# Recommender forward pass with embedding gather, pairwise products and an MLP head

A Trainium2 kernel in raw Bass, and a series of changes to it. Each change is traced through the code, then its result is given.

The kernel scores 2048 samples in eight passes of 256, each cut into eight 32-sample units. The GPSIMD queue gathers embedding rows into two `rows` halves; the tensor, scalar and vector engines normalise each row group through a Gram product, project it, and form the products of each sample's items in PSUM. The scalar engine copies those products into `pairs`, the sync queue re-lays them by DMA into `packed`, and the output layers run one and two passes later. Each engine runs its own program, and counting semaphores such as `gram_prod`, `rows_low`, `pairs_done` and `repacked` order every hand-over.

## The inputs

The reference program's inputs, by name, type and shape:

~~~text
r_dense_t: float32 [2048, 256]
ids: int32 [2048, 26]
tbl_0: float32 [12500, 64]
tbl_1: float32 [12500, 64]
tbl_2: float32 [1000, 64]
tbl_3: float32 [1250, 64]
tbl_4: float32 [12500, 64]
tbl_5: float32 [125000, 64]
tbl_6: float32 [1000, 64]
tbl_7: float32 [1250, 64]
tbl_8: float32 [12500, 64]
tbl_9: float32 [1000, 64]
tbl_10: float32 [12500, 64]
tbl_11: float32 [12500, 64]
tbl_12: float32 [1250, 64]
tbl_13: float32 [125000, 64]
tbl_14: float32 [125000, 64]
tbl_15: float32 [12500, 64]
tbl_16: float32 [12500, 64]
tbl_17: float32 [1000, 64]
tbl_18: float32 [1000, 64]
tbl_19: float32 [1000, 64]
tbl_20: float32 [1250, 64]
tbl_21: float32 [1000, 64]
tbl_22: float32 [1250, 64]
tbl_23: float32 [1250, 64]
tbl_24: float32 [1000, 64]
tbl_25: float32 [1000, 64]
W_top1: float32 [768, 512]
b_top1: float32 [512]
W_top2: float32 [512, 256]
b_top2: float32 [256]
W_top3: float32 [256, 1]
L0_rec_Wd: float32 [128, 256]
L0_rec_gd: float32 [128]
L0_rec_bd: float32 [128]
L0_rec_Ws: float32 [128, 64]
L0_rec_gs: float32 [128]
L0_rec_bs: float32 [128]
L0_rec_Wsi: float32 [32, 26]
L0_rec_gsi: float32 [32]
L0_rec_bsi: float32 [32]
L0_rec_Wl: float32 [512, 528]
L0_rec_gl: float32 [512]
L0_rec_bl: float32 [512]
~~~

## The kernel

This version passes the check below. Parts that the changes do not touch are left out, as marked.

~~~python
from contextlib import ExitStack
import concourse.bass as bass
from concourse import mybir
BATCH = 2048
N_SPARSE = 26
D_SPARSE = 64
D_DENSE = 256
E_DIM = 128
PROJ = 32
N_FLAT = 528
MAXD = 512
DIMS_IN_USE = 384
H1, H2 = 512, 256
EPS = 1e-05
P = 128
BLK = 128
BLOCKS = BATCH // BLK
TILES = BLK * N_SPARSE // P
CHUNK = 64
CHUNK_TILES = CHUNK * N_SPARSE // P
UNIT = 32
UNITS = BLK // UNIT
BANK_B = 512 // PROJ
SPAN = -(-(P + N_SPARSE - 1) // N_SPARSE)
GROUPS = [(0, 8), (8, 14), (14, 20), (20, 26)]
ITEMS = PROJ + 2
GSLOTS = UNIT // 4
STEPS = 5
LAST = STEPS - 1
STRIPS = [(1, 0, 4, 0, 0), (5, 4, 4, 0, 31), (9, 8, 4, 0, 58), (13, 12, 4, 0, 81), (17, 16, 4, 0, 100),
          (21, 20, 4, 0, 115)]
STRIPS += [(25, 24 + n, 1, LAST, 65 + 7 * n) for n in range(4)] + [(29, 28 + n, 1, LAST, 97 + 3 * n) for n in range(4)]
ROW_SUM, ROW_ONE = 64, 96
BODY = 2 * BLK
PASSES = BATCH // BODY
SLOTS = BODY // UNIT
O_CH = MAXD // P
Z_CH = DIMS_IN_USE // P
D_CH = D_DENSE // P
X_CHUNK = 512
X_CHUNKS = BATCH // X_CHUNK
H2_CH = H2 // P
PACK_DMAS = len(STRIPS) + 2
def tile_first(t):
    return t * P // N_SPARSE
def tile_last(t):
    return (t * P + P - 1) // N_SPARSE
def build_program(nc, table, ids, dense, size_c, base_c, eye, mask13, sel_p, sel_q,
                  wst2, gs_b, bs_b, wdt, gd_c, bd_c, wsi13, wl, ga, gb, bsi_c, bsi_p, bsi_q, bs_pick,
                  gl_c, bl_c, w1, b1_c, w2, b2_c, w3, spill, out):
    fp32 = mybir.dt.float32
    f32r = mybir.dt.float32r
    i32 = mybir.dt.int32
    ALU = mybir.AluOpType
    ACT = mybir.ActivationFunctionType
    AX = mybir.AxisListType.X
    with ExitStack() as ctx:
        def sb(name, shape, dt=fp32):
            return ctx.enter_context(nc.sbuf_tensor(name, shape, dt))
        def ps(name, shape):
            return ctx.enter_context(nc.psum_tensor(name, shape, fp32))
        def sem(name):
            return ctx.enter_context(nc.semaphore(name))
# ... lines 64 to 137 left out
        ga_sb = sb("ga_sb", [P, STEPS])
        gb_sb = sb("gb_sb", [P, STEPS])
        fac = sb("fac", [P, STEPS])
        bc_sb = sb("bc_sb", [P, 1])
        bp_sb = sb("bp_sb", [P, STEPS])
        bq_sb = sb("bq_sb", [P, STEPS])
        sel_mem = sb("sel_mem", [P, 4, STEPS, PROJ])
        selp_sb, selq_sb, sel_a, sel_b = [sel_mem[:, n] for n in range(4)]
        cs_sb = lines
        o_mem = sb("o_mem", [P, 2, BODY])
        o_std, o_inv = o_mem[:, 0], o_mem[:, 1]
        x_rows = o_mem[:].rearrange("p h n -> p (h n)")
        head_mem = sb("head_mem", [P, (O_CH + Z_CH + 4 + H2_CH) * BODY])
# ... lines 151 to 212 left out
        y_stdd = sem("y_stdd")
        y_invd = sem("y_invd")
        x_put = sem("x_put")
        items_done = sem("items_done")
        z_done = sem("z_done")
        pairs_done = sem("pairs_done")
        spilled = sem("spilled")
        repacked = sem("repacked")
        packed_high = sem("packed_high")
        packed_low = sem("packed_low")
        sum_put = sem("sum_put")
        o_done = sem("o_done")
        o_squared = sem("o_squared")
# ... lines 226 to 235 left out
        stored = sem("stored")
        def wait(eng, s, value):
            if not isinstance(value, int) or value > 0:
                eng.wait_ge(s, value)
        block = ctx.enter_context(nc.Block())
        def passes(eng, body):
            body(0, 0)
            body(1, 1)
            with eng.Fori(1, PASSES // 2 - 1) as n:
                body(2 * n, 0)
                body(2 * n + 1, 1)
            body(PASSES - 2, 0)
            body(PASSES - 1, 1)
        def at_end(i):
            return isinstance(i, int) and i == PASSES - 1
        def at_start(i):
            return isinstance(i, int) and i == 0
        x_slots = {0: 1, 3: 2, 8: 3}
        halves = [slice(0, STEPS // 2), slice(STEPS // 2, STEPS)]
        def prepares(i):
            return isinstance(i, int) and i < 2
        def place(c):
            return 2 * (c % 2) + c // 2
        def head_slots(i, per_slot, s):
            for back, step in per_slot.get(s, ()):
                j = i - back
                if not isinstance(j, int) or 0 <= j < PASSES:
                    step(j)
        @block.sync
        def _(sp):
            def load(s, dst, src):
                sp.dma_start(dst, src).then_inc(s, 16)
# ... lines 268 to 294 left out
            load(w_in[5], b2_sb[:], b2_c)
            load(w_in[5], w3_sb[:], w3)
            for c in range(1, X_CHUNKS):
                sp.wait_ge(x_pe, c)
                load(dense_in[c], x_dense, dense[:, :, c * X_CHUNK:(c + 1) * X_CHUNK])
            def repack(i, par):
                if at_start(i):
                    sp.wait_ge(x_pe, X_CHUNKS)
                sp.wait_ge(pairs_done, 8 * i + 8)
                load(head_in[par], dense_sb[par], dense[:, :, bass.ds(i * BODY, BODY)])
                wait(sp, packed_low, 3 * i)
                for j in range(4):
                    sp.dma_start(spill[par, :, :, 64 * j:64 * j + 64].rearrange("q p n -> p q n"),
                                 pairs[par][32 * j:32 * j + 32]).then_inc(spilled, 16)
                sp.wait_ge(spilled, 64 * i + 64)
                for p0, q0, nq, step0, row0 in STRIPS:
                    sp.dma_start(packed[row0:row0 + PROJ - p0, step0:step0 + nq, :],
                                 spill[par, 1 + q0:1 + q0 + nq, p0:PROJ].rearrange("q p n -> p q n")
                                 ).then_inc(repacked, 16)
                for row0, q in ((0, 0), (PROJ, ITEMS - 1)):
                    sp.dma_start(packed[row0:row0 + PROJ, LAST, :], spill[par, q]).then_inc(repacked, 16)
            sp.wait_ge(zeroed, 8)
            passes(sp, repack)
            sp.wait_ge(yo_copied, PASSES)
            sp.dma_start(out, y_out[:]).then_inc(stored, 16)
            sp.wait_ge(stored, 16)
        @block.gpsimd
        def _(pool):
            def gather(i, h):
                wait(pool, rows_scaled, 8 * i + 4 * h - 4)
                pool.tensor_copy(idx[h][:], idx_all[:, bass.ds((2 * i + h) * TILES, TILES)]).then_inc(idx_copied, 1)
                pool.wait_ge(idx_copied, 2 * i + h + 1)
                pool.nop(nofuse=True)
                for v, (lo, hi) in enumerate(GROUPS):
                    for t in range(lo, hi):
                        pool.indirect_dma_start(
                            rows[h][:, t, :], None, table,
                            bass.IndirectOffsetOnAxis(ap=idx[h][:, t:t + 1], axis=0)).then_inc(gathered[h][v], 16)
            pool.wait_ge(ids_ready, 7)
            gather(0, 0)
# ... lines 335 to 339 left out
        def _(pe):
            def transposes(q, k_par, v):
                lo, hi = GROUPS[v]
                n = (hi - lo) // 2
                wait(pe, gram_prod, q)
                for m in range(n):
                    src = rows[k_par][:, lo + 2 * m:lo + 2 * m + 2, :].rearrange("p a d -> p (a d)")
                    ins = nc.tensor.transpose(front_ps[:, m * P:(m + 1) * P], src, eye_sb[:])
                ins.then_inc(turned, 1)
            def gram_mm(q, v):
                lo, hi = GROUPS[v]
                pe.wait_ge(turned_sb, q + 1)
                for m in range((hi - lo) // 2):
                    ins = nc.tensor.matmul(front_ps[:, m * P:(m + 1) * P], rows_t[:, m * P:(m + 1) * P], gram[:],
                                           start=True, stop=True)
                ins.then_inc(gram_done, 1)
            def u_mm(u, v):
                pe.wait_ge(rows_low, u + 1)
                wait(pe, u_low, u)
                ch, w = v // 2, v % 2
                for x in range(UNIT // BANK_B):
                    b0 = w * UNIT + x * BANK_B
                    fresh = True
                    for t in range(CHUNK_TILES):
                        lo, hi = max(tile_first(t), b0), min(tile_last(t) + 1, b0 + BANK_B)
                        if lo >= hi:
                            continue
                        both = rows_s[:, ch * CHUNK_TILES + t, :, :].rearrange("p a d -> p (a d)")
                        for part in (pat_h, pat_l):
                            ins = nc.tensor.matmul(
                                u_ps[:, x, (lo - b0) * PROJ:(hi - b0) * PROJ], both,
                                part[:, t, lo - tile_first(t):hi - tile_first(t), :].rearrange("p s q -> p (s q)"),
                                start=fresh, stop=True, skip_group_check=True)
                            fresh = False
                ins.then_inc(u_done, 1)
            def y_mm(u, par):
                pe.wait_ge(u_low, u + 1)
                wait(pe, items_done, u)
                for x in range(UNIT // BANK_B):
                    cut = slice(x * BANK_B, (x + 1) * BANK_B)
                    high = u_h[par][:, cut, :].rearrange("p b q -> p (b q)")
                    low = u_l[par][:, cut, :].rearrange("p b q -> p (b q)")
                    nc.tensor.matmul(y_ps[:, x, :], ws_h[:], high, start=True, stop=False)
                    nc.tensor.matmul(y_ps[:, x, :], ws_l[:], high, start=False, stop=False)
                    ins = nc.tensor.matmul(y_ps[:, x, :], ws_b[:], low, start=False, stop=True)
                ins.then_inc(y_done, 1)
            def z_mm(u, par):
                pe.wait_ge(items_done, u + 1)
                pe.wait_ge(x_put, u + 1)
                wait(pe, pairs_done, u)
                for g in range(GSLOTS):
                    for j in range(4):
                        t = items[par][:, j * GSLOTS + g, :]
                        ins = nc.tensor.matmul(z_ps[32 * j:32 * j + 32, g * ITEMS:(g + 1) * ITEMS],
                                               t[:, 1:1 + PROJ], t, start=True, stop=True)
                ins.then_inc(z_done, 1)
# ... lines 396 to 409 left out
            def ov_mm(i):
                pe.wait_ge(o_squared, O_CH * (i + 1))
                for c in range(O_CH):
                    ins = nc.tensor.matmul(head_ps[:, place(Z_CH), :], ones_sb[:], o_sq[:, c, :],
                                           start=(c == 0), stop=(c == O_CH - 1))
                ins.then_inc(ov_done, 1)
# ... lines 416 to 451 left out
            def x_turn(c):
                pe.wait_ge(x_nrm, c + 1)
                for b in range(X_CHUNK // P):
                    ins = nc.tensor.transpose(x_back[:, b * P:(b + 1) * P], x_rows[:, b * P:(b + 1) * P], eye_sb[:])
                ins.then_inc(x_turned, 1)
            def x_sum_mm(c):
                pe.wait_ge(x_done, c + 1)
                nc.tensor.matmul(x_proj[64:65, :], ones_sb[:, 0:1], x_t[:, c * X_CHUNK:(c + 1) * X_CHUNK],
                                 start=True, stop=True).then_inc(xs_pe, 1)
            def head_early(par):
                return {0: [(2, ov_mm)],
                        2: [(2, lambda j: h1_mm(j, par, 0))], 3: [(2, lambda j: h1_mm(j, par, 2))],
                        4: [(2, lambda j: h2_mm(j, 0))], 5: [(2, yo_mm)],
                        6: [(1, lambda j: o_mm(j, 1))], 7: [(1, lambda j: o_mm(j, 3))]}
            def head_late(par):
                return {2: [(2, lambda j: h1_mm(j, par, 1))], 3: [(2, lambda j: h1_mm(j, par, 3))],
                        4: [(2, lambda j: h2_mm(j, 1))],
                        5: [(1, lambda j: o_mm(j, 0))], 6: [(1, lambda j: o_mm(j, 2))], 7: [(1, lambda j: o_mm(j, 4))]}
            def prepare_slot(t):
                wide = [head_ps[32:64, 0:2, :], head_ps[64:65, 2:4, :], head_ps[96:97, 0:2, :]]
                coef, x_coef, const = [t.rearrange("p a n -> p (a n)") for t in wide]
                if t in x_slots:
                    x_mm(x_slots[t])
                elif t - 1 in x_slots:
                    x_turn(x_slots[t - 1])
                elif t - 2 in x_slots:
                    x_sum_mm(x_slots[t - 2])
                if t == 6:
                    pe.wait_ge(wl_prep, 5)
                    pe.wait_ge(xs_done, 3)
                    for st in range(STEPS):
                        ins = nc.tensor.matmul(coef, sel_b[:, st, :], wl_sb[:, st, :],
                                               start=(st == 0), stop=(st == LAST))
                    ins.then_inc(wl_pe, 1)
                    nc.tensor.matmul(x_coef, bc_sb[0:32, :], wl_sb[0:32, LAST, :],
                                     start=True, stop=True).then_inc(wl_pe, 1)
                elif t == 7:
                    pe.wait_ge(wl_prep, 6)
                    nc.tensor.matmul(const, bc_sb[32:64, :], cs_sb[32:64, 0:MAXD],
                                     start=True, stop=True).then_inc(wl_pe, 1)
                elif t == 11:
                    pe.wait_ge(w_in[4], 4 * 16)
                    pe.wait_ge(xs_done, X_CHUNKS)
                    for c in range(4):
                        for m in range(Z_CH):
                            ins = nc.tensor.matmul(head_ps[:, 0, c:c + 1], w1_sb[:, m, c * P:(c + 1) * P],
                                                   bl_sb[:, m:m + 1], start=(m == 0), stop=(m == Z_CH - 1))
                    ins.then_inc(wl_pe, 1)
            def body(i, par):
                for s in range(SLOTS):
                    u = 8 * i + s
                    ahead = not (at_end(i) and s >= 5)
                    y_mm(u, s % 2)
                    if not (at_end(i) and s == SLOTS - 1):
                        u_mm(u + 1, (s + 1) % 4)
                    if ahead:
                        v, h = (s + 3) % 4, (s + 3) // 4
                        pe.wait_ge(gathered[h % 2][v], (i + 1 + h // 2) * 16 * (GROUPS[v][1] - GROUPS[v][0]))
                        transposes(u + 3, h % 2, v)
                    head_slots(i, head_early(par), s)
                    if prepares(i):
                        prepare_slot(u)
                    if ahead:
                        gram_mm(u + 3, v)
                    head_slots(i, head_late(par), s)
                    z_mm(u, s % 2)
            pe.wait_ge(w_in[1], 4 * 16)
            pe.wait_ge(zeroed, 8)
            pe.wait_ge(prep, 2)
            nc.tensor.transpose(y_ps[:, 0, 0:P], ws2[:], eye_sb[:]).then_inc(prep_pe, 1)
# ... lines 522 to 530 left out
            for v in range(3):
                pe.wait_ge(gathered[0][v], 16 * (GROUPS[v][1] - GROUPS[v][0]))
                transposes(v, 0, v)
                gram_mm(v, v)
            pe.wait_ge(prep_act, 4)
            pe.wait_ge(prep, 19)
            u_mm(0, 0)
            passes(pe, body)
            for i, par in ((PASSES, 0), (PASSES + 1, 1)):
                for s in range(SLOTS):
                    head_slots(i, head_early(par), s)
                    head_slots(i, head_late(par), s)
        @block.scalar
        def _(act):
            def turn_copy(q, v):
                n = (GROUPS[v][1] - GROUPS[v][0]) // 2 * P
                act.wait_ge(turned, q + 1)
                wait(act, gram_done, q)
                nc.scalar.activation(rows_t[:, 0:n], front_ps[:, 0:n], ACT.Copy).then_inc(turned_sb, 1)
            def row_std_f(q, v):
                n = GROUPS[v][1] - GROUPS[v][0]
                act.wait_ge(gram_sum, q + 1)
                wait(act, row_invd, q)
                nc.scalar.activation(row_std[:, 0:n], row_var[:, 0:n], ACT.Sqrt, bias=eps_sb[:],
                                     scale=1.0 / E_DIM).then_inc(row_stdd, 1)
            def rows_high_f(q, v):
                lo, hi = GROUPS[v]
                act.wait_ge(rows_scaled, q + 1)
                wait(act, u_done, q - (2 if v < 3 else 3))
                nc.scalar.activation(rows_s[:, lo:hi, 0, :], rows_f[:, 0:hi - lo, :],
                                     ACT.Copy).then_inc(rows_high, 1)
            def u_high_f(u, par):
                act.wait_ge(u_done, u + 1)
                wait(act, y_done, u - 1)
                nc.scalar.activation(u_h[par][:].rearrange("p b q -> p (b q)"),
                                     u_ps[:].rearrange("p a n -> p (a n)"), ACT.Copy).then_inc(u_high, 1)
            def put_x(u, par, i, h, v):
                wait(act, z_done, u - 1)
                src = x_t[:, bass.ds(i * BODY, BODY)].rearrange("p (j h v g) -> p h v j g", j=4, h=2, v=4)[:, h, v]
                nc.scalar.activation(items[par][:, :, 0].rearrange("p (j g) -> p j g", j=4), src,
                                     ACT.Copy).then_inc(x_put, 1)
            def y_square(u):
                act.wait_ge(y_done, u + 1)
                wait(act, y_summed, u)
                nc.scalar.activation(y_sq[:].rearrange("p b q -> p (b q)"),
                                     y_ps[:].rearrange("p a n -> p (a n)"), ACT.Square).then_inc(y_squared, 1)
            def y_std_f(u):
                act.wait_ge(y_summed, u + 1)
                wait(act, y_invd, u)
                nc.scalar.activation(y_std[:], y_sum[:], ACT.Sqrt, bias=eps_sb[:],
                                     scale=1.0 / PROJ).then_inc(y_stdd, 1)
            def z_copy(u, par, s):
                act.wait_ge(z_done, u + 1)
                nc.scalar.activation(
                    pairs[par][:, :, s * GSLOTS:(s + 1) * GSLOTS].rearrange("p q g -> p g q"),
                    z_ps[:, 0:GSLOTS * ITEMS].rearrange("p (g q) -> p g q", q=ITEMS),
                    ACT.Copy).then_inc(pairs_done, 1)
            def sum_put_f(i):
                nc.scalar.activation(packed[ROW_SUM:ROW_SUM + 1, LAST, :],
                                     x_sum[:, bass.ds(i * BODY, BODY)], ACT.Copy).then_inc(sum_put, 1)
# ... lines 591 to 596 left out
            def o_square(i, c):
                act.wait_ge(o_done, O_CH * i + c + 1)
                nc.scalar.activation(o_sq[:, c, :], head_ps[:, place(c), :], ACT.Square).then_inc(o_squared, 1)
            def o_std_f(i):
                act.wait_ge(ov_done, i + 1)
                nc.scalar.activation(o_std, head_ps[:, place(Z_CH), :], ACT.Sqrt, bias=eps_sb[:],
                                     scale=1.0 / MAXD).then_inc(o_stdd, 1)
            def h1_act(i, c):
                act.wait_ge(h1_done, 4 * i + c + 1)
                nc.scalar.activation(h1_sb[:, c, :], head_ps[:, place(c), :], ACT.Relu, bias=b1f[:, c:c + 1]).then_inc(h1_relu, 1)
            def h2_act(i):
                act.wait_ge(h2_done, H2_CH * (i + 1))
                for c in range(H2_CH):
                    ins = nc.scalar.activation(h2_sb[:, c, :], head_ps[:, place(c), :], ACT.Relu, bias=b2_sb[:, c:c + 1])
                ins.then_inc(h2_relu, 1)
            def yo_copy(i):
                act.wait_ge(yo_done, i + 1)
                nc.scalar.activation(y_out[:, bass.ds(i * BODY, BODY)], head_ps[0:1, 2, :],
                                     ACT.Copy).then_inc(yo_copied, 1)
            head_early = {0: [(2, lambda j: o_square(j, 3))], 1: [(1, sum_put_f)], 3: [(2, lambda j: h1_act(j, 1))],
                          4: [(2, lambda j: h1_act(j, 3)), (1, lambda j: packed_high_f(j, 1))], 5: [(2, h2_act)],
# ... lines 618 to 622 left out
            def prepare_slot(t):
                if t in x_slots:
                    x_square(x_slots[t])
                elif t - 1 in x_slots:
                    x_copy(x_slots[t - 1])
                elif t - 2 in x_slots:
                    x_sum_copy(x_slots[t - 2])
                if t in (8, 9):
                    act.wait_ge(wl_prep, 10)
                    nc.scalar.activation(wl_h[:, halves[t - 8], :], wl_sb[:, halves[t - 8], :],
                                         ACT.Copy).then_inc(wl_act, 1)
            def body(i, par):
                for s in range(SLOTS):
                    u = 8 * i + s
                    split = not (at_end(i) and s >= 6)
                    head_slots(i, head_early, s)
                    if prepares(i) and u - 1 in x_slots:
                        x_std_f(x_slots[u - 1])
                    if not (at_start(i) and s == 0):
                        z_copy(u - 1, par if s else 1 - par, (s - 1) % 8)
                    put_x(u, s % 2, i, s // 4, s % 4)
                    if split:
                        row_std_f(u + 2, (s + 2) % 4)
                    y_square(u)
                    if split:
                        rows_high_f(u + 2, (s + 2) % 4)
                    if not (at_end(i) and s == SLOTS - 1):
                        u_high_f(u + 1, 1 - s % 2)
                    y_std_f(u)
                    if not (at_end(i) and s >= 5):
                        turn_copy(u + 3, (s + 3) % 4)
                    head_slots(i, head_late, s)
                    if prepares(i):
                        prepare_slot(u)
            x_proj = head_ps[:, 0:2, :].rearrange("p a n -> p (a n)")
            x_back = head_ps[:, 2:4, :].rearrange("p a n -> p (a n)")
            def x_square(c):
                act.wait_ge(x_pe, c + 1)
                wait(act, x_summed, c)
                nc.scalar.activation(x_sq, x_proj, ACT.Square).then_inc(x_sqd, 1)
            def x_std_f(c):
                act.wait_ge(x_summed, c + 1)
                wait(act, x_invd, c)
                nc.scalar.activation(x_std[:], x_var[:], ACT.Sqrt, bias=eps_sb[:],
                                     scale=1.0 / E_DIM).then_inc(x_stdd, 1)
            def x_copy(c):
                act.wait_ge(x_turned, c + 1)
                nc.scalar.activation(x_t[:, c * X_CHUNK:(c + 1) * X_CHUNK], x_back, ACT.Identity, bias=bd_sb[:],
                                     scale=gd_sb[:]).then_inc(x_done, 1)
            def x_sum_copy(c):
                act.wait_ge(xs_pe, c + 1)
                nc.scalar.activation(x_sum[:, c * X_CHUNK:(c + 1) * X_CHUNK], x_proj[64:65, :],
                                     ACT.Copy).then_inc(xs_done, 1)
            act.wait_ge(zeroed, 8)
            act.wait_ge(w_in[2], 6 * 16)
            nc.scalar.activation(bs_h[:], bs_sb[:], ACT.Copy).then_inc(prep_act, 1)
            act.wait_ge(prep, 6)
            nc.scalar.activation(ws_h[:], ws_g[:], ACT.Copy).then_inc(prep_act, 1)
            act.wait_ge(prep_pe, 3)
            nc.scalar.activation(wss_h[64:128, :], u_ps[64:128, 0, 0:PROJ], ACT.Copy).then_inc(prep_act, 1)
            act.wait_ge(prep, 9)
            nc.scalar.activation(pat_h[:], pat[:], ACT.Copy).then_inc(prep_act, 1)
            x_square(0)
            x_std_f(0)
            x_copy(0)
            x_sum_copy(0)
            for v in range(3):
                turn_copy(v, v)
                if v < 2:
                    row_std_f(v, v)
                    rows_high_f(v, v)
            act.wait_ge(prep, 19)
            u_high_f(0, 0)
            act.wait_ge(w_in[5], 3 * 16)
            passes(act, body)
            z_copy(UNITS * BLOCKS - 1, 1, 7)
            for i in (PASSES, PASSES + 1):
                for s in range(SLOTS):
                    head_slots(i, head_early, s)
                    head_slots(i, head_late, s)
        @block.vector
        def _(dve):
            V = nc.vector
            def gram_reduce(q, k_par, v):
                lo, hi = GROUPS[v]
                n = hi - lo
                pr = prod[:, 0:n * D_SPARSE].rearrange("p (t d) -> p t d", d=D_SPARSE)
                dve.wait_ge(gram_done, q + 1)
                V.tensor_tensor(pr, front_ps[:, 0:n * D_SPARSE].rearrange("p (t d) -> p t d", d=D_SPARSE),
                                rows[k_par][:, lo:hi, :], ALU.mult).then_inc(gram_prod, 1)
                dve.wait_ge(gram_prod, q + 1)
                V.tensor_reduce(out=row_var[:, 0:n], in_=pr, axis=AX, op=ALU.add).then_inc(gram_sum, 1)
            def scale_rows(q, k_par, v):
                lo, hi = GROUPS[v]
                n = hi - lo
                dve.wait_ge(row_stdd, q + 1)
                V.reciprocal(row_inv[:, 0:n], row_std[:, 0:n]).then_inc(row_invd, 1)
                dve.wait_ge(row_invd, q + 1)
                wait(dve, rows_low, q)
                V.tensor_tensor(rows_f[:, 0:n, :], rows[k_par][:, lo:hi, :],
                                row_inv[:, 0:n].unsqueeze(2).to_broadcast([P, n, D_SPARSE]),
                                ALU.mult).then_inc(rows_scaled, 1)
            def rows_low_f(q, v):
                lo, hi = GROUPS[v]
                dve.wait_ge(rows_high, q + 1)
                V.tensor_tensor(rows_s[:, lo:hi, 1, :], rows_f[:, 0:hi - lo, :],
                                rows_s[:, lo:hi, 0, :].bitcast(fp32), ALU.subtract).then_inc(rows_low, 1)
            def u_low_f(u, par):
                dve.wait_ge(u_high, u + 1)
                wait(dve, y_done, u - 1)
                V.tensor_tensor(u_l[par][0:64].rearrange("p b q -> p (b q)"),
                                u_ps[0:64].rearrange("p a n -> p (a n)"),
                                u_h[par][0:64].rearrange("p b q -> p (b q)").bitcast(fp32),
                                ALU.subtract).then_inc(u_low, 1)
            def y_reduce(u):
                dve.wait_ge(y_squared, u + 1)
                wait(dve, y_stdd, u)
                V.tensor_reduce(out=y_sum[:], in_=y_sq[:], axis=AX, op=ALU.add).then_inc(y_summed, 1)
            def normalise(u, par):
                dve.wait_ge(y_stdd, u + 1)
                V.reciprocal(y_inv[:], y_std[:]).then_inc(y_invd, 1)
                dve.wait_ge(y_invd, u + 1)
                wait(dve, z_done, u - 1)
                V.tensor_tensor(items[par][:, :, 1:1 + PROJ], y_ps[:].rearrange("p a (b q) -> p (a b) q", q=PROJ),
                                y_inv[:].unsqueeze(2).to_broadcast([P, UNIT, PROJ]), ALU.mult).then_inc(items_done, 1)
            def packed_low_f(i, part):
                dve.wait_ge(packed_high, 3 * i + part + 1)
                steps = slice(STEPS * part // 3, STEPS * (part + 1) // 3)
                V.tensor_tensor(packed_l[:, steps, :], packed[:, steps, :], packed_h[:, steps, :].bitcast(fp32),
                                ALU.subtract).then_inc(packed_low, 1)
            def o_inv_f(i, half):
                dve.wait_ge(o_stdd, i + 1)
                cut = slice(half * BODY // 2, (half + 1) * BODY // 2)
                V.reciprocal(o_inv[:, cut], o_std[:, cut]).then_inc(o_invd, 1)
            def z_norm(i):
                dve.wait_ge(o_invd, 2 * (i + 1))
                V.tensor_tensor(z_sb[:], head_ps[:, 0:Z_CH, :], o_inv.unsqueeze(1).to_broadcast([P, Z_CH, BODY]),
                                ALU.mult).then_inc(zn_done, 1)
# ... lines 761 to 767 left out
            def x_norm(c):
                dve.wait_ge(x_stdd, c + 1)
                V.reciprocal(x_inv[:], x_std[:]).then_inc(x_invd, 1)
                dve.wait_ge(x_invd, c + 1)
                wait(dve, x_turned, c)
                V.tensor_tensor(x_rows.rearrange("p (b e) -> p b e", e=E_DIM),
                                x_proj.rearrange("p (b e) -> p b e", e=E_DIM),
                                x_inv[:].unsqueeze(2).to_broadcast([P, X_CHUNK // P, E_DIM]),
                                ALU.mult).then_inc(x_nrm, 1)
            head_early = {1: [(2, lambda j: o_inv_f(j, 1))], 4: [(1, lambda j: packed_low_f(j, 0))]}
            head_late = {0: [(2, lambda j: o_inv_f(j, 0))], 1: [(2, z_norm)],
                         4: [(1, lambda j: packed_low_f(j, 1)), (1, lambda j: packed_low_f(j, 2))]}
            def prepare_slot(t):
                wide = [head_ps[32:64, 0:2, :], head_ps[64:65, 2:4, :], head_ps[96:97, 0:2, :]]
                coef, x_coef, const = [t.rearrange("p a n -> p (a n)") for t in wide]
                if t in x_slots:
                    x_reduce(x_slots[t])
                if t in (0, 1):
                    dve.wait_ge(w_in[3], 8 * 16)
                    V.tensor_reduce(out=wl_mean[:, halves[t]], in_=wl_sb[:, halves[t], :], axis=AX,
                                    op=ALU.add).then_inc(wl_sum, 1)
                    if t == 1:
                        dve.wait_ge(wl_sum, 2)
                        V.tensor_scalar(wl_mean[:], wl_mean[:], 1.0 / MAXD, None, ALU.mult).then_inc(wl_sum, 1)
                        V.tensor_tensor(fac[:], ga_sb[:], gb_sb[:], ALU.mult).then_inc(wl_sum, 1)
                elif t in (2, 3):
                    dve.wait_ge(wl_sum, 4)
                    half = wl_sb[:, halves[t - 2], :]
                    V.tensor_tensor(half, half, wl_mean[:, halves[t - 2]].unsqueeze(2).to_broadcast(
                        [P, half.shape[1], MAXD]), ALU.subtract).then_inc(wl_prep, 1)
                elif t == 4:
                    sel = [P, STEPS, PROJ]
                    V.tensor_tensor(sel_a, selp_sb, bq_sb[:].unsqueeze(2).to_broadcast(sel),
                                    ALU.mult).then_inc(wl_prep, 1)
                    V.tensor_tensor(sel_b, selq_sb, bp_sb[:].unsqueeze(2).to_broadcast(sel),
                                    ALU.mult).then_inc(wl_prep, 1)
                    dve.wait_ge(wl_prep, 4)
                    V.tensor_tensor(sel_b, sel_b, sel_a, ALU.add).then_inc(wl_prep, 1)
                elif t == 6:
                    dve.wait_ge(wl_pe, 2)
                    V.tensor_copy(cs_sb[32:64, 0:MAXD], coef).then_inc(wl_prep, 1)
                if t in (6, 7):
                    half = wl_sb[:, halves[t - 6], :]
                    V.tensor_tensor(half, half, fac[:, halves[t - 6]].unsqueeze(2).to_broadcast(
                        [P, half.shape[1], MAXD]), ALU.mult).then_inc(wl_prep, 1)
                if t == 7:
                    dve.wait_ge(wl_pe, 3)
                    dve.wait_ge(wl_prep, 8)
                    V.tensor_scalar(wl_sb[32:64, LAST, :], cs_sb[32:64, 0:MAXD], ga_sb[32:64, LAST:STEPS], None, ALU.mult)
                    V.tensor_copy(wl_sb[ROW_SUM:ROW_SUM + 1, LAST, :], x_coef).then_inc(wl_prep, 1)
                    V.tensor_scalar(wl_sb[ROW_ONE:ROW_ONE + 1, LAST, :], const, float(E_DIM) / 2.0, None,
                                    ALU.mult).then_inc(wl_prep, 1)
                elif t in (9, 10):
                    half = halves[t - 9]
                    dve.wait_ge(wl_act, t - 8)
                    V.tensor_tensor(wl_l[:, half, :], wl_sb[:, half, :], wl_h[:, half, :].bitcast(fp32),
                                    ALU.subtract).then_inc(wl_prep, 1)
                elif t == 11:
                    dve.wait_ge(wl_pe, 4)
                    V.tensor_tensor(b1f[:], head_ps[:, 0, 0:4], b1_sb[:], ALU.add).then_inc(wl_prep, 1)
                    V.tensor_tensor(w1_sb[:, 0:Z_CH, :], w1_sb[:, 0:Z_CH, :],
                                    gl_sb[:].unsqueeze(2).to_broadcast([P, Z_CH, H1]), ALU.mult).then_inc(wl_prep, 1)
            def body(i, par):
                for s in range(SLOTS):
                    u = 8 * i + s
                    split = not (at_end(i) and s >= 6)
                    h, v = (s + 2) // 4 % 2, (s + 2) % 4
                    if split:
                        gram_reduce(u + 2, h, v)
                        scale_rows(u + 2, h, v)
                    head_slots(i, head_early, s)
                    if prepares(i) and u - 1 in x_slots:
                        x_norm(x_slots[u - 1])
                    y_reduce(u)
                    if split:
                        rows_low_f(u + 2, v)
                    normalise(u, s % 2)
                    if not (at_end(i) and s == SLOTS - 1):
                        u_low_f(u + 1, 1 - s % 2)
                    head_slots(i, head_late, s)
                    if prepares(i):
                        prepare_slot(u)
            V.memset(eps_sb[:], EPS).then_inc(zeroed, 1)
            V.memset(ones_sb[:], 1.0).then_inc(zeroed, 1)
            V.memset(gram[:], 0.0).then_inc(zeroed, 1)
            V.memset(packed[64:128, LAST, :], 0.0).then_inc(zeroed, 1)
            V.memset(packed[96:128, 0:LAST, :], 0.0).then_inc(zeroed, 1)
            V.memset(items[0][:, :, ITEMS - 1], 1.0).then_inc(zeroed, 1)
            V.memset(items[1][:, :, ITEMS - 1], 1.0).then_inc(zeroed, 1)
            dve.wait_ge(zeroed, 7)
            V.memset(packed[ROW_ONE:ROW_ONE + 1, LAST, :], 1.0).then_inc(zeroed, 1)
            dve.wait_ge(w_in[0], 3 * 16)
            three = [P, BLOCKS * 2, CHUNK_TILES]
            def by_tile(t):
                return t.rearrange("p (c t) -> p c t", t=CHUNK_TILES)
            def const(t):
                return t[:].unsqueeze(1).to_broadcast(three)
            V.tensor_scalar(last_sb[:], size_sb[:], -1.0, None, ALU.add).then_inc(ids_ready, 1)
            V.tensor_scalar(ids_f[:], ids_raw[:], 0.0, None, ALU.is_lt).then_inc(ids_ready, 1)
            dve.wait_ge(ids_ready, 2)
            V.tensor_tensor(by_tile(ids_g), by_tile(ids_f), const(size_sb), ALU.mult).then_inc(ids_ready, 1)
            dve.wait_ge(ids_ready, 3)
            V.tensor_tensor(ids_f[:], ids_raw[:], ids_g[:], ALU.add).then_inc(ids_ready, 1)
            dve.wait_ge(ids_ready, 4)
            V.tensor_scalar(ids_g[:], ids_f[:], 0.0, None, ALU.max).then_inc(ids_ready, 1)
            dve.wait_ge(ids_ready, 5)
            V.tensor_tensor(by_tile(ids_f), by_tile(ids_g), const(last_sb), ALU.min).then_inc(ids_ready, 1)
# ... lines 875 to 878 left out
            dve.wait_ge(sums, 1)
            V.tensor_scalar(ws_mean[:], ws_mean[:], 1.0 / E_DIM, None, ALU.mult).then_inc(prep, 1)
            dve.wait_ge(prep, 1)
            V.tensor_scalar(ws2[:], ws2[:], ws_mean[:], None, ALU.subtract).then_inc(prep, 1)
# ... lines 883 to 902 left out
            V.tensor_tensor(pat[:], wsi_sb[:].unsqueeze(2).to_broadcast(four),
                            mask_sb[:].unsqueeze(3).to_broadcast(four), ALU.mult).then_inc(prep, 1)
            dve.wait_ge(prep_act, 3)
            for h in range(2):
                V.tensor_copy(u_l[h][64:96], wss_h[64:96, :].bitcast(fp32).unsqueeze(1).to_broadcast(
                    [32, UNIT, PROJ])).then_inc(prep, 1)
            V.tensor_tensor(wss_l[64:128, :], u_ps[64:128, 0, 0:PROJ], wss_h[64:128, :].bitcast(fp32),
                            ALU.subtract).then_inc(prep, 1)
            dve.wait_ge(prep, 12)
            for h in range(2):
                V.tensor_copy(u_l[h][96:128], wss_l[96:128, :].unsqueeze(1).to_broadcast(
                    [32, UNIT, PROJ])).then_inc(prep, 1)
            V.tensor_tensor(ws_l[:], ws_g[:], ws_h[:].bitcast(fp32), ALU.subtract).then_inc(prep, 1)
            V.tensor_copy(ws_b[0:64, :], ws_h[0:64, :].bitcast(fp32)).then_inc(prep, 1)
            V.tensor_tensor(bs_t[:], bs_sb[:], bs_h[:].bitcast(fp32), ALU.subtract).then_inc(sums, 1)
            V.tensor_scalar(bs_u[:], bs_h[:].bitcast(fp32), pick_sb[:, 0:1], None, ALU.mult).then_inc(sums, 1)
            dve.wait_ge(sums, 7)
            V.tensor_scalar(bs_t[:], bs_t[:], pick_sb[:, 1:2], None, ALU.mult).then_inc(prep, 1)
            dve.wait_ge(prep, 17)
            V.tensor_tensor(ws_b[64:128, :], bs_t[64:128, :], bs_u[64:128, :], ALU.add).then_inc(prep, 1)
            x_reduce(0)
            dve.wait_ge(prep_act, 4)
            V.tensor_tensor(pat_l[:], pat[:], pat_h[:].bitcast(fp32), ALU.subtract).then_inc(prep, 1)
            x_norm(0)
            for v in range(2):
                gram_reduce(v, 0, v)
                scale_rows(v, 0, v)
                rows_low_f(v, v)
            u_low_f(0, 0)
            passes(dve, body)
            for i in (PASSES, PASSES + 1):
                for s in range(SLOTS):
                    head_slots(i, head_early, s)
                    head_slots(i, head_late, s)
def kernel(**inputs):
# ... lines 938 to 947 left out
    first_of = np.array([tile_first(t) for t in range(CHUNK_TILES)])
    mask = (of_sample - first_of)[:, :, None] == np.arange(SPAN)[None, None, :]
    part = np.arange(P)
    p_of = np.zeros((P, STEPS), int)
    q_of = np.zeros((P, STEPS), int)
    valid = np.zeros((P, STEPS), bool)
    for p0, q0, nq, step0, row0 in STRIPS:
        n = PROJ - p0
        p_of[row0:row0 + n, step0:step0 + nq] = p0 + np.arange(n)[:, None]
        q_of[row0:row0 + n, step0:step0 + nq] = q0 + np.arange(nq)[None, :]
        valid[row0:row0 + n, step0:step0 + nq] = True
    valid &= p_of > q_of
    wl_t = a["L0_rec_Wl"].T
    wl = np.zeros((P, STEPS, MAXD), f32)
    wl[valid] = wl_t[((p_of + 1) * p_of // 2 + q_of + 1)[valid]]
    one = np.arange(PROJ)
# ... lines 964 to 1005 left out
    arrays, args = {}, {}
    for name, v in given.items():
        v = np.ascontiguousarray(v)
        arrays[f"in_{name}"] = v
        args[name] = nc.dram_tensor(f"in_{name}", v.shape, _mybir.dt.from_np(v.dtype), kind="ExternalInput").ap()
    out = nc.dram_tensor("out_y", (1, BATCH), _mybir.dt.float32, kind="ExternalOutput").ap()
    spill = nc.dram_tensor("spill", (2, ITEMS, PROJ, BODY), _mybir.dt.float32, kind="Internal").ap()
    build_program(nc, spill=spill, out=out, **args)
    r = run(nc, [arrays], core_ids=[0])
    y = r.results[0]["out_y"].reshape(PASSES, 4, 2, UNITS, GSLOTS).transpose(0, 2, 3, 1, 4)
    return y.reshape(BATCH, 1)
~~~

## The check

Each version is built for the chip and then run in the instruction-level simulator with its race detector on. The run must end, and the outputs must be finite and agree with the reference within bounds. A version can fail by a data race (a PSUM bank conflict among them), a semaphore race, a deadlock, NaN or inf, wrong values, a read of memory that it has not written, or a refusal by the build. The simulator fills memory that was never written with NaN and refuses most reads of bytes that still belong to an earlier tile.

## Change 1, to the kernel above

~~~diff
--- before.py
+++ after.py
@@ -25,11 +25,10 @@
 GROUPS = [(0, 8), (8, 14), (14, 20), (20, 26)]
 ITEMS = PROJ + 2
 GSLOTS = UNIT // 4
-STEPS = 5
+STEPS = 6
 LAST = STEPS - 1
-STRIPS = [(1, 0, 4, 0, 0), (5, 4, 4, 0, 31), (9, 8, 4, 0, 58), (13, 12, 4, 0, 81), (17, 16, 4, 0, 100),
-          (21, 20, 4, 0, 115)]
-STRIPS += [(25, 24 + n, 1, LAST, 65 + 7 * n) for n in range(4)] + [(29, 28 + n, 1, LAST, 97 + 3 * n) for n in range(4)]
+STRIPS = [(0, 0, 5, 0, 0), (1, 0, 5, 0, 32), (3, 0, 5, 0, 56), (2, 0, 5, 0, 64), (0, 5, 3, 0, 80), (2, 5, 3, 0, 112),
+          (1, 5, 2, 3, 80), (3, 5, 2, 3, 104), (1, 7, 1, LAST, 72), (3, 7, 1, LAST, 104)]
 ROW_SUM, ROW_ONE = 64, 96
 BODY = 2 * BLK
 PASSES = BATCH // BODY
@@ -40,14 +39,14 @@
 X_CHUNK = 512
 X_CHUNKS = BATCH // X_CHUNK
 H2_CH = H2 // P
-PACK_DMAS = len(STRIPS) + 2
+PACK_DMAS = 4 * (len(STRIPS) + 2)
 def tile_first(t):
     return t * P // N_SPARSE
 def tile_last(t):
     return (t * P + P - 1) // N_SPARSE
 def build_program(nc, table, ids, dense, size_c, base_c, eye, mask13, sel_p, sel_q,
                   wst2, gs_b, bs_b, wdt, gd_c, bd_c, wsi13, wl, ga, gb, bsi_c, bsi_p, bsi_q, bs_pick,
-                  gl_c, bl_c, w1, b1_c, w2, b2_c, w3, spill, out):
+                  gl_c, bl_c, w1, b1_c, w2, b2_c, w3, out):
     fp32 = mybir.dt.float32
     f32r = mybir.dt.float32r
     i32 = mybir.dt.int32
@@ -141,7 +140,7 @@
         bc_sb = sb("bc_sb", [P, 1])
         bp_sb = sb("bp_sb", [P, STEPS])
         bq_sb = sb("bq_sb", [P, STEPS])
-        sel_mem = sb("sel_mem", [P, 4, STEPS, PROJ])
+        sel_mem = packed[:, 0:3, :].rearrange("p s n -> p (s n)").rearrange("p (a s q) -> p a s q", a=4, s=STEPS)
         selp_sb, selq_sb, sel_a, sel_b = [sel_mem[:, n] for n in range(4)]
         cs_sb = lines
         o_mem = sb("o_mem", [P, 2, BODY])
@@ -216,7 +215,6 @@
         items_done = sem("items_done")
         z_done = sem("z_done")
         pairs_done = sem("pairs_done")
-        spilled = sem("spilled")
         repacked = sem("repacked")
         packed_high = sem("packed_high")
         packed_low = sem("packed_low")
@@ -303,16 +301,17 @@
                 sp.wait_ge(pairs_done, 8 * i + 8)
                 load(head_in[par], dense_sb[par], dense[:, :, bass.ds(i * BODY, BODY)])
                 wait(sp, packed_low, 3 * i)
+                for block_q, q0, nq, step0, row0 in STRIPS:
+                    for j in range(4):
+                        n = PROJ - 8 * block_q
+                        src = pairs[par][32 * j + 8 * block_q:32 * j + PROJ]
+                        q = 1 + 8 * block_q + q0
+                        sp.dma_start(packed[row0:row0 + n, step0:step0 + nq, 64 * j:64 * j + 64],
+                                     src[:, q:q + nq, :]).then_inc(repacked, 16)
                 for j in range(4):
-                    sp.dma_start(spill[par, :, :, 64 * j:64 * j + 64].rearrange("q p n -> p q n"),
-                                 pairs[par][32 * j:32 * j + 32]).then_inc(spilled, 16)
-                sp.wait_ge(spilled, 64 * i + 64)
-                for p0, q0, nq, step0, row0 in STRIPS:
-                    sp.dma_start(packed[row0:row0 + PROJ - p0, step0:step0 + nq, :],
-                                 spill[par, 1 + q0:1 + q0 + nq, p0:PROJ].rearrange("q p n -> p q n")
-                                 ).then_inc(repacked, 16)
-                for row0, q in ((0, 0), (PROJ, ITEMS - 1)):
-                    sp.dma_start(packed[row0:row0 + PROJ, LAST, :], spill[par, q]).then_inc(repacked, 16)
+                    src = pairs[par][32 * j:32 * j + 32]
+                    sp.dma_start(packed[0:32, LAST, 64 * j:64 * j + 64], src[:, 0, :]).then_inc(repacked, 16)
+                    sp.dma_start(packed[32:64, LAST, 64 * j:64 * j + 64], src[:, ITEMS - 1, :]).then_inc(repacked, 16)
             sp.wait_ge(zeroed, 8)
             passes(sp, repack)
             sp.wait_ge(yo_copied, PASSES)
@@ -794,7 +793,7 @@
                     dve.wait_ge(wl_sum, 4)
                     half = wl_sb[:, halves[t - 2], :]
                     V.tensor_tensor(half, half, wl_mean[:, halves[t - 2]].unsqueeze(2).to_broadcast(
-                        [P, half.shape[1], MAXD]), ALU.subtract).then_inc(wl_prep, 1)
+                        [P, STEPS // 2, MAXD]), ALU.subtract).then_inc(wl_prep, 1)
                 elif t == 4:
                     sel = [P, STEPS, PROJ]
                     V.tensor_tensor(sel_a, selp_sb, bq_sb[:].unsqueeze(2).to_broadcast(sel),
@@ -851,7 +850,7 @@
             V.memset(ones_sb[:], 1.0).then_inc(zeroed, 1)
             V.memset(gram[:], 0.0).then_inc(zeroed, 1)
             V.memset(packed[64:128, LAST, :], 0.0).then_inc(zeroed, 1)
-            V.memset(packed[96:128, 0:LAST, :], 0.0).then_inc(zeroed, 1)
+            V.memset(packed[96:128, 3:LAST, :], 0.0).then_inc(zeroed, 1)
             V.memset(items[0][:, :, ITEMS - 1], 1.0).then_inc(zeroed, 1)
             V.memset(items[1][:, :, ITEMS - 1], 1.0).then_inc(zeroed, 1)
             dve.wait_ge(zeroed, 7)
@@ -951,10 +950,10 @@
     p_of = np.zeros((P, STEPS), int)
     q_of = np.zeros((P, STEPS), int)
     valid = np.zeros((P, STEPS), bool)
-    for p0, q0, nq, step0, row0 in STRIPS:
-        n = PROJ - p0
-        p_of[row0:row0 + n, step0:step0 + nq] = p0 + np.arange(n)[:, None]
-        q_of[row0:row0 + n, step0:step0 + nq] = q0 + np.arange(nq)[None, :]
+    for block_q, q0, nq, step0, row0 in STRIPS:
+        n = PROJ - 8 * block_q
+        p_of[row0:row0 + n, step0:step0 + nq] = 8 * block_q + np.arange(n)[:, None]
+        q_of[row0:row0 + n, step0:step0 + nq] = 8 * block_q + q0 + np.arange(nq)[None, :]
         valid[row0:row0 + n, step0:step0 + nq] = True
     valid &= p_of > q_of
     wl_t = a["L0_rec_Wl"].T
@@ -1009,8 +1008,7 @@
         arrays[f"in_{name}"] = v
         args[name] = nc.dram_tensor(f"in_{name}", v.shape, _mybir.dt.from_np(v.dtype), kind="ExternalInput").ap()
     out = nc.dram_tensor("out_y", (1, BATCH), _mybir.dt.float32, kind="ExternalOutput").ap()
-    spill = nc.dram_tensor("spill", (2, ITEMS, PROJ, BODY), _mybir.dt.float32, kind="Internal").ap()
-    build_program(nc, spill=spill, out=out, **args)
+    build_program(nc, out=out, **args)
     r = run(nc, [arrays], core_ids=[0])
     y = r.results[0]["out_y"].reshape(PASSES, 4, 2, UNITS, GSLOTS).transpose(0, 2, 3, 1, 4)
     return y.reshape(BATCH, 1)
~~~

The change sets `STEPS` to six, re-lays `STRIPS`, copies `pairs` straight into `packed` without the `spill` round trip, and places `sel_mem` inside `packed[:, 0:3, :]`. Two things are to be checked: whether the last use of `sel_mem` precedes the first `repack` write into `packed`, and whether `STRIPS`, the `LAST`-step copies and the memsets fill every cell of `packed`, each pair once.

`sel_mem` takes 4 × 6 × 32 = 768 elements per partition, the three 256-element steps of `packed[:, 0:3, :]`. The vector engine works on it in slot 4 and raises `wl_prep` to 5; the tensor engine reads `sel_b` last, in slot 6, after `pe.wait_ge(wl_prep, 5)`. The first `repack` waits for `pairs_done` of 8, so for `z_copy` of unit 7 and `z_mm` of slot 7. The Trainium skill's page "TensorE: Matmul & The Clock Gate" states that matmuls complete in program order, so that read is over. The memset now starts at step 3 and stays off `sel_mem`.

In steps 0 to 4 the first four strips fill rows 0–79. Rows 80–127 come from two strips in steps 0–2, and from strips to row 111 then zeros in steps 3–4. Step 5 has the copies in rows 0–63, strips in 72–95 and 104–111, memsets or `sum_put_f` elsewhere. Each block of eight q splits 5+3 or 5+2+1, so `valid &= p_of > q_of` keeps all 496 pairs once. The 48 DMAs equal `PACK_DMAS`.

Verdict: it passes the check.

Result: the version passed the check.

## Change 2, to the kernel above

This one passes the check and is taken as given; a later change starts from it.

~~~diff
--- before.py
+++ after.py
@@ -553,6 +553,14 @@
                 wait(act, row_invd, q)
                 nc.scalar.activation(row_std[:, 0:n], row_var[:, 0:n], ACT.Sqrt, bias=eps_sb[:],
                                      scale=1.0 / E_DIM).then_inc(row_stdd, 1)
+            def rows_scale_f(q, k_par, v):
+                lo, hi = GROUPS[v]
+                act.wait_ge(row_invd, q + 1)
+                wait(act, rows_low, q)
+                for t in range(lo, hi):
+                    ins = nc.scalar.activation(rows_f[:, t - lo, :], rows[k_par][:, t, :], ACT.Copy,
+                                               scale=row_inv[:, t - lo:t - lo + 1])
+                ins.then_inc(rows_scaled, 1)
             def rows_high_f(q, v):
                 lo, hi = GROUPS[v]
                 act.wait_ge(rows_scaled, q + 1)
~~~

## Change 3, on top of change 2

This one passes the check and is taken as given; later changes start from it.

~~~diff
--- before.py
+++ after.py
@@ -500,19 +500,19 @@
             def body(i, par):
                 for s in range(SLOTS):
                     u = 8 * i + s
-                    ahead = not (at_end(i) and s >= 5)
+                    ahead = not (at_end(i) and s >= 4)
                     y_mm(u, s % 2)
                     if not (at_end(i) and s == SLOTS - 1):
                         u_mm(u + 1, (s + 1) % 4)
                     if ahead:
-                        v, h = (s + 3) % 4, (s + 3) // 4
+                        v, h = s % 4, s // 4 + 1
                         pe.wait_ge(gathered[h % 2][v], (i + 1 + h // 2) * 16 * (GROUPS[v][1] - GROUPS[v][0]))
-                        transposes(u + 3, h % 2, v)
+                        transposes(u + 4, h % 2, v)
                     head_slots(i, head_early(par), s)
                     if prepares(i):
                         prepare_slot(u)
                     if ahead:
-                        gram_mm(u + 3, v)
+                        gram_mm(u + 4, v)
                     head_slots(i, head_late(par), s)
                     z_mm(u, s % 2)
             pe.wait_ge(w_in[1], 4 * 16)
@@ -535,6 +535,9 @@
             pe.wait_ge(prep_act, 4)
             pe.wait_ge(prep, 19)
             u_mm(0, 0)
+            pe.wait_ge(gathered[0][3], 16 * (GROUPS[3][1] - GROUPS[3][0]))
+            transposes(3, 0, 3)
+            gram_mm(3, 3)
             passes(pe, body)
             for i, par in ((PASSES, 0), (PASSES + 1, 1)):
                 for s in range(SLOTS):
@@ -642,23 +645,24 @@
             def body(i, par):
                 for s in range(SLOTS):
                     u = 8 * i + s
-                    split = not (at_end(i) and s >= 6)
+                    h, v = (s + 3) // 4 % 2, (s + 3) % 4
                     head_slots(i, head_early, s)
                     if prepares(i) and u - 1 in x_slots:
                         x_std_f(x_slots[u - 1])
                     if not (at_start(i) and s == 0):
                         z_copy(u - 1, par if s else 1 - par, (s - 1) % 8)
                     put_x(u, s % 2, i, s // 4, s % 4)
-                    if split:
-                        row_std_f(u + 2, (s + 2) % 4)
+                    if not (at_end(i) and s >= 5):
+                        row_std_f(u + 3, v)
                     y_square(u)
-                    if split:
-                        rows_high_f(u + 2, (s + 2) % 4)
                     if not (at_end(i) and s == SLOTS - 1):
                         u_high_f(u + 1, 1 - s % 2)
                     y_std_f(u)
+                    if not (at_end(i) and s >= 4):
+                        turn_copy(u + 4, s % 4)
                     if not (at_end(i) and s >= 5):
-                        turn_copy(u + 3, (s + 3) % 4)
+                        rows_scale_f(u + 3, h, v)
+                        rows_high_f(u + 3, v)
                     head_slots(i, head_late, s)
                     if prepares(i):
                         prepare_slot(u)
@@ -696,11 +700,12 @@
             x_sum_copy(0)
             for v in range(3):
                 turn_copy(v, v)
-                if v < 2:
-                    row_std_f(v, v)
-                    rows_high_f(v, v)
+                row_std_f(v, v)
+                rows_scale_f(v, 0, v)
+                rows_high_f(v, v)
             act.wait_ge(prep, 19)
             u_high_f(0, 0)
+            turn_copy(3, 3)
             act.wait_ge(w_in[5], 3 * 16)
             passes(act, body)
             z_copy(UNITS * BLOCKS - 1, 1, 7)
@@ -720,16 +725,11 @@
                                 rows[k_par][:, lo:hi, :], ALU.mult).then_inc(gram_prod, 1)
                 dve.wait_ge(gram_prod, q + 1)
                 V.tensor_reduce(out=row_var[:, 0:n], in_=pr, axis=AX, op=ALU.add).then_inc(gram_sum, 1)
-            def scale_rows(q, k_par, v):
-                lo, hi = GROUPS[v]
-                n = hi - lo
+            def invert_rows(q, v):
+                n = GROUPS[v][1] - GROUPS[v][0]
                 dve.wait_ge(row_stdd, q + 1)
+                wait(dve, rows_scaled, q)
                 V.reciprocal(row_inv[:, 0:n], row_std[:, 0:n]).then_inc(row_invd, 1)
-                dve.wait_ge(row_invd, q + 1)
-                wait(dve, rows_low, q)
-                V.tensor_tensor(rows_f[:, 0:n, :], rows[k_par][:, lo:hi, :],
-                                row_inv[:, 0:n].unsqueeze(2).to_broadcast([P, n, D_SPARSE]),
-                                ALU.mult).then_inc(rows_scaled, 1)
             def rows_low_f(q, v):
                 lo, hi = GROUPS[v]
                 dve.wait_ge(rows_high, q + 1)
@@ -838,17 +838,16 @@
             def body(i, par):
                 for s in range(SLOTS):
                     u = 8 * i + s
-                    split = not (at_end(i) and s >= 6)
-                    h, v = (s + 2) // 4 % 2, (s + 2) % 4
-                    if split:
-                        gram_reduce(u + 2, h, v)
-                        scale_rows(u + 2, h, v)
+                    if not (at_end(i) and s >= 5):
+                        h, v = (s + 3) // 4 % 2, (s + 3) % 4
+                        gram_reduce(u + 3, h, v)
+                        invert_rows(u + 3, v)
                     head_slots(i, head_early, s)
                     if prepares(i) and u - 1 in x_slots:
                         x_norm(x_slots[u - 1])
                     y_reduce(u)
-                    if split:
-                        rows_low_f(u + 2, v)
+                    if not (at_end(i) and s >= 6):
+                        rows_low_f(u + 2, (s + 2) % 4)
                     normalise(u, s % 2)
                     if not (at_end(i) and s == SLOTS - 1):
                         u_low_f(u + 1, 1 - s % 2)
@@ -934,8 +933,10 @@
             x_norm(0)
             for v in range(2):
                 gram_reduce(v, 0, v)
-                scale_rows(v, 0, v)
+                invert_rows(v, v)
                 rows_low_f(v, v)
+            gram_reduce(2, 0, 2)
+            invert_rows(2, 2)
             u_low_f(0, 0)
             passes(dve, body)
             for i in (PASSES, PASSES + 1):
~~~

## Change 4, on top of change 3

~~~diff
--- before.py
+++ after.py
@@ -500,7 +500,7 @@
             def body(i, par):
                 for s in range(SLOTS):
                     u = 8 * i + s
-                    ahead = not (at_end(i) and s >= 4)
+                    ahead = not (at_end(i) and s >= 5)
                     y_mm(u, s % 2)
                     if not (at_end(i) and s == SLOTS - 1):
                         u_mm(u + 1, (s + 1) % 4)
~~~

The change lets the tensor engine's `ahead` work run one slot longer in the last pass, through `s == 4`. Two things are to be checked: whether the `gathered[h % 2][v]` count awaited in that slot is reached by the gathers issued, and whether the added `transposes` and `gram_mm` have a matching `turn_copy` to raise `turned_sb`.

In the last pass i is 7, and at `s == 4` the code gives v = 0 and h = 4 // 4 + 1 = 2. The wait becomes `gathered[0][0]` at (7 + 1 + 1) × 16 × 8 = 1152. One gather of a block raises that semaphore by 8 × 16 = 128. The batch has `BLOCKS` = 16 blocks, alternating between two halves, so half 0 is gathered eight times and the count ends at 1024. No ninth block exists to supply the other 128.

The added `gram_mm(u + 4, v)` is for unit 64 and needs `turned_sb` of 65, while `turn_copy(u + 4, s % 4)` still stops at `s >= 4` and gives 64. That second fault lies behind the first, because `pe.wait_ge(gathered[h % 2][v], ...)` precedes `transposes`.

The tensor engine therefore stops in slot 4 before `h2_mm` and `z_mm(60)`. The scalar engine passes `z_copy(59)`, leaving `pairs_done` at 60, and stops in slot 5 at `h2_act(5)`, which needs `h2_done` of 12. The sync queue's `repack(7, 1)` waits for `pairs_done` of 64. Nothing left can release the tensor engine.

Verdict: it deadlocks.

Result: the version deadlocked.

~~~text
DeadlockException: Deadlock detected!
simulate(): machine quiescent with 9 timeline(s) still parked — deadlock:
  The program has branches, so an instruction said to be still to come may never run.
  Core 0: PE is stuck at I-4440 (EventSemaphore, just before kernel.py:347): gath00 (Sem114) is 1024 and must be >= 1152. Everything found on this core that adds to it has run; PL I-485 (DMACopy, kernel.py:330) is the last in program order.
  Core 0: PL is stuck at I-8038 (EventSemaphore): barrier_Pool_Activation_PE_DVE_SP_gather (Sem96) is 0 and must be >= 4. SP I-8035 (Drain, just after kernel.py:319) would add 1, but comes 23 instructions after I-248, where SP is stuck; 3 more instructions would add to it.
[cut]
~~~

## Change 5, on top of change 3

~~~diff
--- before.py
+++ after.py
@@ -505,9 +505,9 @@
                     if not (at_end(i) and s == SLOTS - 1):
                         u_mm(u + 1, (s + 1) % 4)
                     if ahead:
-                        v, h = s % 4, s // 4 + 1
+                        v, h = (s + 3) % 4, (s + 3) // 4
                         pe.wait_ge(gathered[h % 2][v], (i + 1 + h // 2) * 16 * (GROUPS[v][1] - GROUPS[v][0]))
-                        transposes(u + 4, h % 2, v)
+                        transposes(u + 3, h % 2, v)
                     head_slots(i, head_early(par), s)
                     if prepares(i):
                         prepare_slot(u)
~~~

The change makes the tensor engine's body transpose unit `u + 3` with that unit's group and `rows` half, while `gram_mm` keeps the number `u + 4`. Two things are to be checked: whether `transposes`, `turn_copy`, `gram_mm` and `gram_reduce` handle the same unit and group at each count, and whether the `gram_prod` wait in `transposes` protects the `front_ps` data that `gram_reduce` reads.

The prologue already runs `transposes(3, 0, 3)` and `gram_mm(3, 3)`, so `gram_done` reaches 4 before the body. In body slot 0 the new line is `transposes(u + 3, h % 2, v)` with u = 0, v = 3, h = 0, so unit 3 is transposed a second time. The scalar engine's next copy is `turn_copy(4, 0)`, 512 columns wide, against three 128-column transposes of group 3, and `gram_mm` is called with unit 4 and v = 3. Unit and group no longer agree.

Inside that second call `wait(pe, gram_prod, q)` has q = 3, met by `gram_reduce(2, 0, 2)` in the vector prologue. The vector engine's body opens with `gram_reduce(3, 0, 3)`, which starts on `gram_done` of 4 and reads `front_ps[:, 0:384]`; its increment would be `gram_prod` of 4. The tensor engine's other waits before this point, `u_low` of 1, `rows_low` of 2 and `gathered[0][3]`, are all met by earlier work.

So the transposes write the `front_ps` bank while the vector engine may be reading it. The Trainium skill's page "PSUM — Partial Sum Buffer" calls this a collision that the hardware does not arbitrate. It precedes any use of the mismatched group.

Verdict: it fails with a data race.

Result: the version failed with a data race.

~~~text
PsumBankConflict: PSUM bank conflict (core 0): PE WRITE(front_ps) and the earlier DVE READ(front_ps) both use PSUM bank 0, partitions 0-31, and nothing orders them: the earlier instruction is DVE instruction #57 and engine PE is only synchronized with DVE instructions through #56. Two engines may not access one 2048-byte PSUM bank within the same 32-partition quadrant at the same time, reads included and whether or not their bytes overlap (here partitions 0-127 on DVE and 0-127 on PE): the bank is one single-ported RAM per partition and the hardware does not arbitrate. On trn2 the NEFF runs to completion and NRT reports TRAINIUM_NC_ERROR_TYPE_PSUM_COLLISION (NRT_EXEC_COMPLETED_WITH_ERR, code 1004), a colliding read can return corrupted data and a colliding Activation or DVE write is mostly dropped; measured for every pairing of a PE write, an Activation read or write and a DVE read or write in one block, clean across quadrants and across banks. Order the two with a semaphore wait, or put them on different banks. (neuron-cc's scheduler fences such pairs, in a pass concourse does not run; Tile serializes the accesses to each PSUM bank.)
[cut]
~~~
